# Four-round graph network with mean and max neighbour aggregation

A Trainium2 kernel in raw Bass, and a series of changes to it. Each change is traced through the code, then its result is given.

The kernel runs four rounds over 200000 edges and 12500 nodes: rounds 0 and 1 average neighbour rows, rounds 2 and 3 take maxima. GpSimd gathers edge rows from a DRAM table into an eight-slot ring, while some groups go through a `side` buffer filled by other queues. PE reduces each group with one-hot matmuls into PSUM (in rounds 2 and 3 it picks from running maxima that the DVE scanned), and the 128-column windows are merged into `comp`. A second phase walks 14 chunks of seven node tiles: ACT copies windows, PE transposes and spreads them, the DVE updates the nodes, and SP stores the next table. Raw semaphores order everything, and phase buffers share one SBUF `arena`.

## The inputs

The reference program's inputs, by name, type and shape:

~~~text
x: float32 [12500, 96]
src: int32 [200000]
dst: int32 [200000]
edge_attr_32: float32 [200000, 32]
L1_gnn_W1_msg: float32 [96, 96]
L1_gnn_W1_edge: float32 [32, 96]
L1_gnn_W1_root: float32 [96, 96]
L1_gnn_b1: float32 [96]
L1_gnn_W2_msg: float32 [96, 96]
L1_gnn_W2_edge: float32 [32, 96]
L1_gnn_W2_root: float32 [96, 96]
L1_gnn_b2: float32 [96]
~~~

## The kernel

This version passes the check below. Parts that the changes do not touch are left out, as marked.

~~~python
from contextlib import ExitStack
import numpy as np
import concourse.bass as bass
from concourse import mybir
F32 = mybir.dt.float32
BF16 = mybir.dt.bfloat16
I32 = mybir.dt.int32
U32 = mybir.dt.uint32
ALU = mybir.AluOpType
ACT = mybir.ActivationFunctionType
AXIS = mybir.AxisListType
P = 128
N, D = 12500, 96
E, DE = 200000, 32
GRP = 4
GROUPS = -(-E // (P * GRP))
COLS = GROUPS * GRP
SLOTS = P * COLS
RING = 8
UNIT = 4
HOTS = 4
SCANS = 4
PLAN = {r: {0: (15, 2), 1: (15, 3)} for r in (0, 1)} | {r: {0: (15, 0)} for r in (2, 3)}
SWEEPS = -(-GROUPS // RING)
LAST = GROUPS - (SWEEPS - 1) * RING
W = GRP * P
WHOLE = E // P
REST = E - P * WHOLE
SIDES = {r: {e: (SWEEPS - 1) // span for e, (span, _) in PLAN[r].items()} for r in PLAN}
ASIDE = {r: {(b + 1) * PLAN[r][e][0] * RING + PLAN[r][e][1]: (e, b) for e in PLAN[r] for b in range(SIDES[r][e])} for r in PLAN}
TILES = -(-N // P)
LEFT = N - (TILES - 1) * P
CHUNK = 7
CHUNKS = TILES // CHUNK
NPAD = P * TILES
X = D + 2
WIDE = NPAD + P
BIG = float(np.finfo(np.float32).max)
EPS = 1e-5
SLOPE = 0.01
ROUNDS = 4
ARENA = 10112
BANK = 512
PREP_START = 3
PREP_ALL = 17
PREP_MAX = 21
# ... lines 47 to 49 left out
assert 6 * COLS <= TILES * D and N < NPAD
def known(q):
    return isinstance(q, int)
def after(q, n):
    return q >= n if known(q) else True
def pipeline(engine, body, lag):
    first = 2 + lag + (2 + lag) % 2
    pairs = (CHUNKS - first - 1) // 2
    for k in range(first):
        body(k, k % 2)
    with engine.Fori(0, pairs) as i:
        for s in range(2):
            body(i * 2 + (first + s), s)
    for k in range(first + 2 * pairs, CHUNKS + lag):
        body(k, k % 2)
def has(k, lag):
    return 0 <= k - lag < CHUNKS if known(k) else True
def gnn(nc, x, srcs, cur, prev, nxt, cur_r, prev_r, eat, wm1, we1, wr1, b1, wm2, we2, wr2, b2, out):
    with ExitStack() as ctx:
        def sb(name, shape, dt=F32):
            return ctx.enter_context(nc.sbuf_tensor(name, shape, dt))
        def sem(name):
            return ctx.enter_context(nc.semaphore(name))
        def sems(name, of, slots=0):
            one = (lambda n: [sem(f"{n}_slot{s}") for s in range(slots)]) if slots else sem
            return {k: one(f"{name}_{k}") for k in of}
        flags = nc.dram_tensor("flags", (SLOTS,), F32).ap()
        tables = [nc.dram_tensor(f"table{r}", (NPAD, D), F32).ap() for r in range(ROUNDS)]
        comp = sb("comp", [X, WIDE])
        xs = sb("xs", [P, TILES * D])
        root = sb("root", [P, TILES * D])
        part = [root[:, k * COLS:(k + 1) * COLS] for k in range(6)]
        cur_i, prev_i, next_i = (part[k].bitcast(I32) for k in range(3))
        hi_i, relf = prev_i, part[1]
        node1, startf, endf = part[3:6]
        row_cur, row_prev, row_flag = part[0].bitcast(I32), part[1].bitcast(I32), part[2]
        src_sb = sb("src_sb", [P, COLS], U32)
        meta = sb("meta", [P, 3, COLS], BF16)
        base = sb("base", [1, COLS], I32)
        node_base = sb("node_base", [1, TILES], I32)
        base_f = sb("base_f", [1, TILES])
        counts = sb("counts", [1, TILES])
# ... lines 92 to 94 left out
        arena = sb("arena", [P, ARENA])
        def carve(at, shape, dt=F32, parts=P):
            n = int(np.prod(shape[1:]))
            w = n if dt == F32 else n // 2
            v = arena[0:parts, at:at + w]
            v = v if dt == F32 else v.bitcast(dt)
            names = "abcd"[:len(shape) - 1]
            if len(names) > 1:
                v = v.rearrange(f"p ({' '.join(names)}) -> p {' '.join(names)}",
                                **{c: m for c, m in zip(names, shape[1:])})
            return v, at + w
        hot, at = carve(0, [P, HOTS, GRP, P])
        tile_hot, at2 = carve(at, [P, HOTS, GRP, TILES], BF16)
        fe, at = carve(at, [P, 2, UNIT * W])
        run, at = carve(at, [D, SCANS, W], parts=D)
        runT, at = carve(at, [P, SCANS, GRP, D])
        assert max(at, at2) <= ARENA
        start_b, _ = carve(0, [P, COLS], BF16)
        win_c, at = carve(0, [P, 2, CHUNK, X])
        spread_c, at = carve(at, [P, 2, CHUNK, P])
        hbuf, at = carve(at, [P, 2, CHUNK, D])
        nout, at = carve(at, [P, 2, CHUNK, D])
        hT, at = carve(at, [D + 1, 2, CHUNK * P], parts=D + 1)
        tmp, at = carve(at, [P, CHUNK, D])
        win_f, at = carve(at, [X, 2, CHUNK, P], parts=X)
# ... lines 120 to 139 left out
        ps = ctx.enter_context(nc.psum_tensor("ps", [P, 8 * BANK], F32))
        WIN, ROWS, RUNT, COUNT = 0, 2 * BANK, 6 * BANK, 2 * BANK
        IDS = 4 * BANK
        ids = ps[:, IDS:IDS + P]
        TRANS, PROD = 2 * BANK, 4 * BANK
        SPREAD = {0: (4 * BANK, 6 * BANK), 1: (0, 0), 2: (0, 0), 3: (4 * BANK, 6 * BANK)}
        LAG_SPREAD = {0: 1, 1: 0, 2: 0, 3: 1}
        LAG_PROD = {1: 2, 2: 2}
        LAGS = {0: 1, 1: 3, 2: 3, 3: 1}
        POOL_HOTS = {0: 3, 1: 7, 2: 5, 3: 4}
        rounds, sums, maxima, projected = range(ROUNDS), (0, 1), (2, 3), (1, 2)
        s_dst, s_next, s_src, s_w = sem("dst_in"), sem("next_dst_in"), sem("src_in"), sem("weights_in")
        s_row, flag_row, s_flags = sem("dst_rows_in"), sem("flag_row_steps"), sem("flags_stored")
# ... lines 153 to 166 left out
        rows_ps, scanned = sems("rows_in_psum", maxima), sems("scanned", maxima)
        runT_ps, runT_sb = sems("running_transposed", maxima), sems("running_in_sbuf", maxima)
        wins = sems("windows_copied", rounds)
        win_ps, win_sb = sems("windows_transposed", rounds), sems("windows_in_sbuf", rounds)
        spread_1h, spread_ps = sems("spread_onehots_of_pool", rounds), sems("nodes_in_psum", rounds)
        spread_1h_dve = sems("spread_onehots_of_dve", [r for r in rounds if POOL_HOTS[r] < CHUNK])
        rel_ready, stepA = sems("node_rel_ready", rounds), sems("node_steps", rounds)
        stats_done, aggr_done, std_done = (sems(n, (0, 1)) for n in ("stats_done", "aggr_done", "std_done"))
        rstd_done, nbias_done, normed = (sems(n, (0, 1)) for n in ("rstd_done", "nbias_done", "normed"))
        ht_ps, ht_sb = sems("transposed", projected), sems("transposes_copied", projected)
        prod, root_sb = sems("products_ready", projected), sems("root_ready", projected)
        out_sb = sems("table_rows_ready", projected)
        tstored = sems("table_stored", rounds, 2)
        out_stored = sem("output_stored")
        STEPS = {0: 4, 1: 2, 2: 2, 3: 3}
        READ = {0: 3, 1: 1, 2: 1, 3: 1}
        def table_view(t, q):
            return t[bass.ds(q * (CHUNK * P), CHUNK * P), :].rearrange("(t p) d -> p t d", p=P)
        def chunk(buffer, q):
            return buffer[:, bass.ds(q * (CHUNK * D), CHUNK * D)].rearrange("p (t d) -> p t d", t=CHUNK)
        def came(r, slot):
            return 16 * sum(min(WHOLE - g * GRP, GRP) for k in range(r) for g in range(slot, GROUPS, RING) if g not in ASIDE[k])
        def sweeps(engine, r, body):
            marked = sorted({g // RING for g in ASIDE[r]})
            def passed(i):
                return {seat: sum(g // RING < i and g % RING == seat for g in ASIDE[r]) for _, seat in PLAN[r].values()}
            body(0, RING, passed(0), {})
            next_to = 1
            for at in marked + [SWEEPS - 1]:
                if next_to < at:
                    with engine.Fori(next_to, at) as i:
                        body(i, RING, passed(at), {})
                if at >= next_to:
                    body(at, RING if at < SWEEPS - 1 else LAST, passed(at), {g % RING: ASIDE[r][g] for g in ASIDE[r] if g // RING == at})
                next_to = at + 1
        def side_rows(engine, r, e, b, p):
            span, seat = PLAN[r][e]
            at = bass.ds(b * (span * RING * GRP) + (span * RING + seat) * GRP, GRP)
            for k, row in enumerate(numbers(engine.engine, src_sb[p:p + 1, at], N - 1)):
                engine.dma_start(side[p:p + 1, e, k, 0:D], tables[r][bass.ds(row, 1), :]).then_inc(side_in[r, e][k % 2], 16)
        def tail_rows(engine, r):
            for p in range(REST):
                row, = numbers(engine.engine, src_sb[p:p + 1, WHOLE:WHOLE + 1], N - 1)
                engine.dma_start(tail[p:p + 1, 0, 0:D], tables[r][bass.ds(row, 1), :]).then_inc(tail_in, 16)
        def side_sums(engine, r, e):
            for s in range(2):
                engine.wait_ge(tstored[r][s], 16 * (CHUNKS // 2))
            if e == 0:
                engine.wait_ge(prep, PREP_ALL)
                tail_rows(engine, r)
            span, seat = PLAN[r][e]
            with engine.Fori(0, SIDES[r][e]) as b:
                engine.wait_ge(picked[r], b * (span * RING) + (seat + 1))
                for p in range(P):
                    side_rows(engine, r, e, b, p)
        def numbers(engine, ap, most=NPAD):
            return nc.values_load_multi_w_load_instructions(
                ap, engines=[engine], min_val=0, max_val=most,
                skip_runtime_bounds_check_because="ranks are below the count of nodes")[1]
        block = ctx.enter_context(nc.Block())
        @block.sync
        def _(sp):
            sp.wait_ge(xpad, 1)
            def load_x(g):
                t0, t1 = 2 * CHUNK * g, min(2 * CHUNK * (g + 1), TILES - 1)
                sp.dma_start(xs[:, t0 * D:t1 * D].rearrange("p (t d) -> p t d", d=D),
                             x[t0 * P:t1 * P, :].rearrange("(t p) d -> p t d", p=P)).then_inc(s_x[g], 16)
                if t1 == TILES - 1:
                    sp.dma_start(xs[0:LEFT, t1 * D:], x[t1 * P:N, :]).then_inc(s_x[g], 16)
            for g in range(3):
                load_x(g)
            for q in range(CHUNKS):
                sp.wait_ge(normed[0], q + 1)
                sp.dma_start(table_view(tables[0], q), hbuf[:, q % 2]).then_inc(tstored[0][q % 2], 16)
                if q % 2 == 0 and 3 + q // 2 < CHUNKS // 2:
                    load_x(3 + q // 2)
                elif q == 8:
                    sp.dma_start(src_sb[:, :], srcs.bitcast(U32)).then_inc(s_src, 16)
                elif q == 9:
                    sp.dma_start(cur_i, cur).then_inc(s_dst, 16)
                elif q == 10:
                    sp.dma_start(prev_i, prev).then_inc(s_dst, 16)
            sp.dma_start(next_i, nxt).then_inc(s_next, 16)
            def store_table(r):
                with sp.Fori(0, CHUNKS // 2) as i:
                    for s in range(2):
                        if r == 0:
                            sp.wait_ge(stepA[0], (i * 2 + s) * STEPS[0] + READ[0])
                        else:
                            sp.wait_ge(out_sb[r], i * 2 + (s + 1))
                        sp.dma_start(table_view(tables[r + 1], i * 2 + s), nout[:, s]).then_inc(tstored[r + 1][s], 16)
            def load_units(r):
                def unit(i, u, n):
                    if after(i, 1):
                        sp.wait_ge(scanned[r], i * RING + (u * UNIT - UNIT))
                    at = bass.ds(i * (RING * W) + u * UNIT * W, n * W)
                    sp.dma_start(fe[0:D, u, 0:n * W],
                                 flags[at].rearrange("(a n) -> a n", a=1).to_broadcast([D, n * W])).then_inc(fe_in[r][u], 16)
                    sp.dma_start(fe[D:P, u, 0:n * W], eat[:, at]).then_inc(fe_in[r][u], 16)
                for s in range(2):
                    sp.wait_ge(tstored[r][s], 16 * (CHUNKS // 2))
                sp.wait_ge(root_sb[r - 1], CHUNKS)
                for u in range(2):
                    unit(0, u, UNIT)
                tail_rows(sp, r)
                span, seat = PLAN[r][0]
                units = 2 * span
                with sp.Fori(0, SIDES[r][0]) as b:
                    sp.wait_ge(rows_ps[r], b * (span * RING) + (seat + 1))
                    for t in range(units):
                        unit(b * span + (1 + t // 2), t % 2, UNIT)
                        for p in range(t * P // units, (t + 1) * P // units):
                            side_rows(sp, r, 0, b, p)
                with sp.Fori(SIDES[r][0] * span + 1, SWEEPS - 1) as i:
                    for u in range(2):
                        unit(i, u, UNIT)
                unit(SWEEPS - 1, 0, UNIT)
                unit(SWEEPS - 1, 1, LAST - UNIT)
            side_sums(sp, 0, 0)
            store_table(0)
            sp.dma_start(row_cur, cur_r).then_inc(s_row, 16)
            sp.dma_start(row_prev, prev_r).then_inc(s_row, 16)
            sp.wait_ge(flag_row, 3)
            sp.dma_start(flags.rearrange("(p k) -> p k", p=P), row_flag).then_inc(s_flags, 16)
            side_sums(sp, 1, 0)
            store_table(1)
            sp.wait_ge(s_flags, 16)
            load_units(2)
            store_table(2)
            load_units(3)
            with sp.Fori(0, CHUNKS - 1) as q:
                sp.wait_ge(stepA[3], q * STEPS[3] + STEPS[3])
                sp.dma_start(table_view(out, q), chunk(xs, q)).then_inc(out_stored, 16)
            sp.wait_ge(stepA[3], CHUNKS * STEPS[3])
            t0 = TILES - CHUNK
            sp.dma_start(out[t0 * P:(TILES - 1) * P, :].rearrange("(t p) d -> p t d", p=P),
                         xs[:, t0 * D:(TILES - 1) * D].rearrange("p (t d) -> p t d", d=D)).then_inc(out_stored, 16)
            sp.dma_start(out[(TILES - 1) * P:N, :], xs[0:LEFT, (TILES - 1) * D:]).then_inc(out_stored, 16)
            sp.wait_ge(out_stored, 16 * (CHUNKS + 1))
        @block.gpsimd
        def _(pool):
            pool.memset(ident[:], 0.0).then_inc(const, 1)
            pool.memset(ident_b[:], 0.0).then_inc(const, 1)
            pool.memset(upto_b[:], 1.0).then_inc(const, 1)
            pool.memset(ones_b[:], 1.0).then_inc(const, 1)
            pool.wait_ge(const, 4)
            for eye in (ident, ident_b):
                pool.affine_select(out=eye[:], in_=eye[:], compare_op=ALU.not_equal, fill=1.0, base=0,
                                   pattern=[[-1, P]], channel_multiplier=1).then_inc(const, 1)
            pool.affine_select(out=upto_b[:], in_=upto_b[:], compare_op=ALU.is_ge, fill=0.0, base=0,
                               pattern=[[1, P]], channel_multiplier=-1).then_inc(const, 1)
            pool.wait_ge(const, 7)
            pool.affine_select(out=upto_b[:], in_=upto_b[:], compare_op=ALU.is_gt, fill=0.0, base=0,
                               pattern=[[0, P]], channel_multiplier=1).then_inc(const, 1)
            for to, w, step, first in ((iota_0, P, 1, 0), (iota_1, P, 1, 1), (iota_b, P, 1, 0), (tile_at, TILES, P, 0)):
                pool.iota(to[:], pattern=[[step, w]], base=first, channel_multiplier=0,
                          allow_small_or_imprecise_dtypes=True).then_inc(const, 1)
            pool.memset(comp[:], 0.0).then_inc(cleared, 1)
            pool.wait_ge(s_src, 16)
            for r in range(ROUNDS):
                for s in range(2):
                    pool.wait_ge(tstored[r][s], 16 * (CHUNKS // 2))
                used = picked[r] if r in sums else rows_ps[r]
                for g in range(GROUPS):
                    if g in ASIDE[r]:
                        continue
                    if g >= RING:
                        pool.wait_ge(used, (g - RING if g - RING not in ASIDE[r] else g - 2 * RING) + 1)
                    for j in range(GRP):
                        c = g * GRP + j
                        if c >= WHOLE:
                            continue
                        pool.indirect_dma_start(rows[:, g % RING, j, 0:D], None, tables[r][:, :],
                                                bass.IndirectOffsetOnAxis(src_sb[:, c:c + 1], 0)
                                                ).then_inc(landed[g % RING], 16)
                pool.wait_ge(folded[r], COLS)
                def spread(k, s):
                    if not has(k, 0):
                        return
                    pool.wait_ge(rel_ready[r], k + 1)
                    if after(k, 2):
                        pool.wait_ge(spread_ps[r], k - 1)
                    pool.sem_inc(pool_go, 1)
                    for j in range(POOL_HOTS[r]):
                        pool.tensor_scalar(spread_c[:, s, j, :], iota_1[:, :], rel_c[:, s, j:j + 1],
                                           None, ALU.is_equal).then_inc(spread_1h[r], 1)
                pipeline(pool, spread, 0)
        @block.scalar
        def _(act):
# ... lines 356 to 361 left out
            def deviation(k, q, s):
                act.wait_ge(aggr_done[k], q * CHUNK + CHUNK)
                if after(q, 2):
                    act.wait_ge(rstd_done[k], q - 1)
                act.activation(std[:, s], mv[:, s, :, 1], ACT.Sqrt, bias=eps[:, 0:1]).then_inc(std_done[k], 1)
            def norm(k, q, s):
                act.wait_ge(nbias_done[k], q + 1)
                if after(q, 2):
                    if k == 0:
                        act.wait_ge(tstored[0][s], (q // 2) * 16)
                    else:
                        act.wait_ge(ht_ps[1], q - 1)
                for j in range(CHUNK):
                    m = act.activation(hbuf[:, s, j, :], xs[:, bass.ds(q * (CHUNK * D) + j * D, D)], ACT.Relu,
                                       bias=nbias[:, s, j:j + 1], scale=rstd[:, s, j:j + 1])
                m.then_inc(normed[k], 1)
# ... lines 378 to 382 left out
            for r in range(ROUNDS):
                def copy_running(g, slot):
                    act.wait_ge(runT_ps[r], g + 1)
                    if after(g, SCANS):
                        act.wait_ge(picked[r], g - (SCANS - 1))
                    act.copy(runT[:, slot % SCANS].rearrange("p k d -> p (k d)"),
                             ps[:, RUNT + slot % 2 * BANK:RUNT + slot % 2 * BANK + GRP * D]).then_inc(runT_sb[r], 1)
                def windows(g, slot):
                    act.wait_ge(picked[r], g + 1)
                    for j, at in enumerate(numbers(act.engine, base[0:1, bass.ds(g * GRP, GRP)])):
                        if not (known(g) and g == 0 and j == 0):
                            act.wait_ge(folded[r], g * GRP + j)
                        act.copy(comp[0:D, bass.ds(at, P)], ps[0:D, WIN + slot % 2 * BANK + j * P:WIN + slot % 2 * BANK + (j + 1) * P]
                                 ).then_inc(folded[r], 1)
                def extract(i, n, seen, here):
                    for j in range(n):
                        g = i * RING + j
                        if after(g, 1):
                            copy_running(g - 1, j - 1)
                        if after(g, 2):
                            windows(g - 2, j - 2)
                if r:
                    act.wait_ge(win_sb[r - 1], CHUNKS)
                    act.wait_ge(stepA[r - 1], CHUNKS * STEPS[r - 1])
                    if r - 1 in projected:
                        act.wait_ge(root_sb[r - 1], CHUNKS)
                else:
                    act.wait_ge(const, 12)
                    act.wait_ge(prep, PREP_ALL)
                act.copy(ids, iota_b[:, :]).then_inc(ids_placed, 1)
                if r in sums:
                    act.wait_ge(s_src, 16)
# ... lines 415 to 417 left out
                    copy_running(GROUPS - 1, LAST - 1)
                    windows(GROUPS - 2, LAST - 2)
                    windows(GROUPS - 1, LAST - 1)
                if r == 0:
                    act.wait_ge(count_steps, 4)
                ahead = 1 if r == 1 else 2
                def starts_of(k):
                    return numbers(act.engine, node_base[0:1, bass.ds(k * CHUNK, CHUNK)])
                def windows_of(k, s, starts):
                    w = X if r == 0 else D
                    if after(k, 2):
                        act.wait_ge(win_ps[r], k - 1)
                    for j, at in enumerate(starts):
                        act.copy(win_f[0:w, s, j, :], comp[0:w, bass.ds(at, P)]).then_inc(wins[r], 1)
                def stage_rel(k, s):
                    if after(k, 2):
                        act.wait_ge(spread_1h[r], (k - 1) * POOL_HOTS[r])
                        if r in spread_1h_dve:
                            act.wait_ge(spread_1h_dve[r], (k - 1) * (CHUNK - POOL_HOTS[r]))
                    act.copy(rel_c[:, s], node_rel[:, bass.ds(k * CHUNK, CHUNK)]).then_inc(rel_ready[r], 1)
                def nodes(k, s):
                    if known(k) and k == 0:
                        if r:
                            stage_rel(0, 0)
                        first = starts_of(0)
                        act.wait_ge(folded[r], COLS)
                        windows_of(0, 0, first)
                        if ahead == 2:
                            windows_of(1, 1, starts_of(1))
                    if has(k, 0):
                        act.wait_ge(win_ps[r], k + 1)
                        if after(k, 2):
                            act.wait_ge(spread_ps[r], k - 1)
                        w = X if r == 0 else D
                        act.copy(win_c[:, s, :, 0:w], ps[:, 0:CHUNK * P].rearrange("p (t c) -> p t c", c=P)[:, :, 0:w]
                                 ).then_inc(win_sb[r], 1)
                    if r in projected and has(k, LAG_PROD[r] + 1):
                        q, qs = k - LAG_PROD[r] - 1, (s + LAG_PROD[r] + 1) % 2
                        act.wait_ge(prod[r], q + 1)
                        if after(q, 2):
                            act.wait_ge(tstored[r + 1][qs], (q - qs) * 8)
                        pv = ps[:, PROD:PROD + CHUNK * 256].rearrange("p (t c) -> p t c", c=256)
                        act.copy(nout[:, qs], pv[:, :, 0:D]).then_inc(out_sb[r], 1)
                        rv = pv[:, :, D:2 * D]
                        if known(q) and q == CHUNKS - 1:
                            act.wait_ge(prod[r], CHUNKS + 1)
                            rv = ps[:, SPREAD[r][qs]:SPREAD[r][qs] + CHUNK * P].rearrange("p (t c) -> p t c", c=P)[:, :, 0:D]
                        act.copy(chunk(root, q), rv).then_inc(root_sb[r], 1)
                    if r == 1 and has(k, 1):
                        deviation(1, k - 1, 1 - s)
                    if not known(k) or k + 1 < CHUNKS:
                        if r:
                            stage_rel(k + 1, 1 - s)
                    if not known(k) or k + ahead < CHUNKS:
                        windows_of(k + ahead, (s + ahead) % 2, starts_of(k + ahead))
                    if r == 1 and has(k, 1):
                        norm(1, k - 1, 1 - s)
                pipeline(act, nodes, LAGS[r])
        @block.tensor
        def _(pe):
            pe.wait_ge(const, 12)
# ... lines 479 to 486 left out
            for r in range(ROUNDS):
                def gathered(g, i, j, seen, here):
                    if j in here:
                        e, b = here[j]
# ... lines 491 to 500 left out
                    return got
                def sum_windows(i, n, seen, here):
                    w = X if r == 0 else D
                    for j in range(n):
# ... lines 505 to 516 left out
                        if r == 0:
                            pe.wait_ge(tile_ready, g + 1)
                            last = known(g) and g == GROUPS - 1
                            pe.matmul(ps[0:1, COUNT:COUNT + GRP * TILES], ones_b[:, :],
                                      tile_hot[:, j % HOTS].rearrange("p k t -> p (k t)"),
                                      start=(known(g) and g == 0), stop=last, skip_group_check=True).then_inc(counted, 1)
                def rows_of(i, g, slot, seen, here):
                    u, q = slot // UNIT, slot % UNIT
                    if q == 0:
# ... lines 526 to 535 left out
                def back(g, slot):
                    pe.wait_ge(scanned[r], g + 1)
                    if after(g, 2):
                        pe.wait_ge(runT_sb[r], g - 1)
                    for k in range(GRP):
                        at = RUNT + slot % 2 * BANK + k * D
                        m = pe.transpose(ps[:, at:at + D], run[:, slot % SCANS, k * P:(k + 1) * P], ident[0:D, 0:D])
                    m.then_inc(runT_ps[r], 1)
                def pick(g, slot):
                    pe.wait_ge(runT_sb[r], g + 1)
                    pe.wait_ge(hot_ready[r], g + 1)
                    if after(g, 2):
                        pe.wait_ge(folded[r], g * GRP - GRP)
                    for k in range(GRP):
                        at = WIN + slot % 2 * BANK + k * P
                        m = pe.matmul(ps[0:D, at:at + P], runT[:, slot % SCANS, k, :], hot[:, slot % HOTS, k, :],
                                      start=True, stop=True)
                    m.then_inc(picked[r], 1)
                def max_windows(i, n, seen, here):
                    for j in range(n):
                        g = i * RING + j
# ... lines 557 to 564 left out
                else:
                    if r == 2:
                        pe.wait_ge(s_w, 16 * 8)
                    sweeps(pe, r, max_windows)
                    back(GROUPS - 1, LAST - 1)
                    pick(GROUPS - 2, LAST - 2)
                    pick(GROUPS - 1, LAST - 1)
                pe.wait_ge(folded[r], COLS)
                w = X if r == 0 else D
                lag = LAG_SPREAD[r]
                def nodes(k, s):
                    if has(k, 0):
                        pe.wait_ge(wins[r], k * CHUNK + CHUNK)
                        if after(k, 1):
                            pe.wait_ge(win_sb[r], k)
                            if lag == 0:
                                pe.wait_ge(stepA[r], (k - 1) * STEPS[r] + READ[r])
                        for j in range(CHUNK):
                            m = pe.transpose(ps[:, j * P:j * P + w], win_f[0:w, s, j, :], ident[0:w, 0:w])
                        m.then_inc(win_ps[r], 1)
                    if r in projected and has(k, LAG_PROD[r]):
                        q, qs = k - LAG_PROD[r], (s + LAG_PROD[r]) % 2
                        if r == 1:
                            pe.wait_ge(normed[1], q + 1)
                        else:
                            pe.wait_ge(stepA[2], q * STEPS[2] + STEPS[2])
                        if after(q, 1):
                            pe.wait_ge(ht_sb[r], q)
                        for j in range(CHUNK):
                            m = pe.transpose(ps[0:D, TRANS + j * P:TRANS + (j + 1) * P], hbuf[:, qs, j, :], ident[:, :])
                        m.then_inc(ht_ps[r], 1)
                    if has(k, lag):
                        q, qs = k - lag, (s + lag) % 2
                        pe.wait_ge(win_sb[r], q + 1)
                        pe.wait_ge(spread_1h[r], q * POOL_HOTS[r] + POOL_HOTS[r])
                        if r in spread_1h_dve:
                            pe.wait_ge(spread_1h_dve[r], q * (CHUNK - POOL_HOTS[r]) + (CHUNK - POOL_HOTS[r]))
                        if lag and after(q, 2):
                            pe.wait_ge(stepA[r], (q - 2) * STEPS[r] + READ[r])
                        at_spread = SPREAD[r][qs]
                        for j in range(CHUNK):
                            m = pe.matmul(ps[:, at_spread + j * P:at_spread + j * P + w], spread_c[:, qs, j, :],
                                          win_c[:, qs, j, 0:w], start=True, stop=True)
                        m.then_inc(spread_ps[r], 1)
                    if r in projected and has(k, LAG_PROD[r]):
                        q, qs = k - LAG_PROD[r], (s + LAG_PROD[r]) % 2
                        pe.wait_ge(ht_sb[r], q + 1)
                        if after(q, 1):
                            pe.wait_ge(root_sb[r], q)
                        elif r == 1:
                            pe.wait_ge(s_w, 16 * 8)
                        last = known(q) and q == CHUNKS - 1
                        cols = D if last else 2 * D
                        for j in range(CHUNK):
                            m = pe.matmul(ps[:, PROD + 256 * j:PROD + 256 * j + cols], hT[:, qs, j * P:(j + 1) * P],
                                          wcat[:, r - 1, 0:cols], start=True, stop=True)
                        m.then_inc(prod[r], 1)
                        if last:
                            pe.wait_ge(stepA[r], q * STEPS[r] + READ[r])
                            at_spread = SPREAD[r][qs]
                            for j in range(CHUNK):
                                m = pe.matmul(ps[:, at_spread + j * P:at_spread + j * P + D], hT[:, qs, j * P:(j + 1) * P],
                                              wcat[:, r - 1, D:2 * D], start=True, stop=True)
                            m.then_inc(prod[r], 1)
                pipeline(pe, nodes, LAGS[r])
        @block.vector
        def _(dve):
            steps = [0]
            def step(ins):
                steps[0] += 1
                ins.then_inc(prep, 1)
                dve.wait_ge(prep, steps[0])
            dve.memset(wcat[:], 0.0).then_inc(dveinit, 1)
            dve.memset(xs[LEFT // 32 * 32:P, (TILES - 1) * D:], 0.0).then_inc(xpad, 1)
            step(dve.memset(eps[:], EPS))
            def stats_of(k, q, s):
# ... lines 641 to 651 left out
            def invert(k, q, s):
                dve.wait_ge(std_done[k], q + 1)
                if after(q, 2):
                    dve.wait_ge(normed[k], q - 1)
                dve.reciprocal(rstd[:, s], std[:, s]).then_inc(rstd_done[k], 1)
                dve.wait_ge(rstd_done[k], q + 1)
                dve.scalar_tensor_tensor(nbias[:, s], mv[:, s, :, 0], -1.0, rstd[:, s], ALU.mult,
                                         ALU.mult).then_inc(nbias_done[k], 1)
            for q in range(CHUNKS + 1):
                if q < CHUNKS:
                    if q % 2 == 0:
                        dve.wait_ge(s_x[q // 2], 32 if q == CHUNKS - 2 else 16)
                    stats_of(0, q, q % 2)
                if q:
                    invert(0, q - 1, (q - 1) % 2)
            dve.wait_ge(s_dst, 32)
            step(dve.tensor_tensor(startf, cur_i, prev_i, ALU.not_equal))
            step(dve.tensor_copy(start_b[:], startf))
# ... lines 670 to 689 left out
            for r in range(ROUNDS):
# ... lines 691 to 702 left out
                def fold(g, slot):
                    w = X if r == 0 else D
                    dve.wait_ge(picked[r], g + 1)
                    for j, at in enumerate(numbers(dve.engine, base[0:1, bass.ds(g * GRP, GRP)])):
# ... lines 707 to 709 left out
                        of = WIN + slot % 2 * BANK + j * P
                        dve.tensor_tensor(win, win, ps[0:w, of:of + P], ALU.add).then_inc(folded[r], 1)
                def scan(i, g, slot):
                    if slot % UNIT == 0:
# ... lines 714 to 723 left out
                    dve.tensor_tensor_scan(run[:, slot % SCANS], fe[0:D, slot // UNIT, q * W:(q + 1) * W],
                                           ps[0:D, ROWS + slot % 2 * BANK:ROWS + slot % 2 * BANK + W], initial,
                                           ALU.min, ALU.max).then_inc(scanned[r], 1)
                def stage_ids(g, j, here):
                    if after(g, RING):
                        dve.wait_ge(picked[0], g - (RING - 1))
                    to = side[:, here[j][0]] if j in here else rows[:, j]
                    dve.tensor_copy(to[:, :, D + 1], node1[:, bass.ds(g * GRP, GRP)]).then_inc(ids_ready, 1)
                def add_windows(i, n, seen, here):
                    for j in range(n):
                        g = i * RING + j
# ... lines 735 to 738 left out
                        fold(g, j)
                def run_maxima(i, n, seen, here):
                    for j in range(n):
                        g = i * RING + j
                        scan(i, g, j)
                        hots(g, j)
                for s in range(2):
                    dve.wait_ge(tstored[r][s], 16 * (CHUNKS // 2))
                dve.wait_ge(ids_placed, r + 1)
                if r in sums:
# ... lines 749 to 760 left out
                if r == 1:
# ... lines 762 to 764 left out
                    dve.wait_ge(s_row, 32)
                    dve.tensor_tensor(row_flag, row_cur, row_prev, ALU.not_equal).then_inc(flag_row, 1)
                    dve.wait_ge(flag_row, 1)
                    dve.tensor_scalar(row_flag, row_flag, -2.0, 1.0, ALU.mult, ALU.add).then_inc(flag_row, 1)
                    dve.wait_ge(flag_row, 2)
                    dve.tensor_scalar(row_flag, row_flag, BIG, None, ALU.mult).then_inc(flag_row, 1)
                sweeps(dve, r, add_windows if r in sums else run_maxima)
                if r == 0:
                    dve.wait_ge(counted, GROUPS)
                    count = ps[0:1, COUNT:COUNT + GRP * TILES].rearrange("p (k t) -> p t k", k=GRP)
                    dve.tensor_reduce(counts[:], count, AXIS.X, ALU.add).then_inc(count_steps, 1)
                    dve.wait_ge(count_steps, 1)
                    dve.tensor_tensor_scan(base_f[:], iota_1[0:1, 0:1].to_broadcast([1, TILES]), counts[:], 0.0,
                                           ALU.mult, ALU.add).then_inc(count_steps, 1)
                    dve.wait_ge(count_steps, 2)
                    dve.tensor_tensor(base_f[:], base_f[:], counts[:], ALU.subtract).then_inc(count_steps, 1)
                    dve.wait_ge(count_steps, 3)
                    dve.tensor_copy(node_base[:], base_f[:]).then_inc(count_steps, 1)
                dve.wait_ge(folded[r], COLS)
                lag = LAG_SPREAD[r]
                if r in projected:
                    dve.memset(hT[D:D + 1], 1.0).then_inc(dve_go, 1)
                def spread_of(k, s):
                    dve.wait_ge(rel_ready[r], k + 1)
                    if after(k, 2):
                        dve.wait_ge(spread_ps[r], k - 1)
                    for j in range(POOL_HOTS[r], CHUNK):
                        dve.tensor_scalar(spread_c[:, s, j, :], iota_1[:, :], rel_c[:, s, j:j + 1],
                                          None, ALU.is_equal).then_inc(spread_1h_dve[r], 1)
                def nodes(k, s):
                    if r == 0 and has(k, 0):
                        dve.wait_ge(win_sb[0], k + 1)
                        if after(k, 2):
                            dve.wait_ge(spread_1h[0], (k - 1) * POOL_HOTS[0])
                            dve.wait_ge(spread_1h_dve[0], (k - 1) * (CHUNK - POOL_HOTS[0]))
                        at = bass.ds(k * CHUNK, CHUNK)
                        dve.tensor_tensor(rel_c[:, s], win_c[:, s, :, D + 1], tile_at[:, at],
                                          ALU.subtract).then_inc(rel_ready[0], 1)
                        dve.tensor_tensor(node_rel[:, at], win_c[:, s, :, D + 1], tile_at[:, at],
                                          ALU.subtract).then_inc(dve_go, 1)
                    if r in projected and has(k, LAG_PROD[r]):
                        q, qs = k - LAG_PROD[r], (s + LAG_PROD[r]) % 2
                        dve.wait_ge(ht_ps[r], q + 1)
                        if after(q, 2):
                            dve.wait_ge(prod[r], q - 1)
                        dve.tensor_copy(hT[0:D, qs, :], ps[0:D, TRANS:TRANS + CHUNK * P]).then_inc(ht_sb[r], 1)
                    if r == 1 and has(k, 1):
                        invert(1, k - 1, 1 - s)
# ... lines 813 to 824 left out
                    def a(ins, done):
                        ins.then_inc(stepA[r], 1)
                        if done < n:
                            dve.wait_ge(stepA[r], q * n + done)
                    dve.wait_ge(spread_ps[r], q + 1)
                    sv = ps[:, SPREAD[r][qs]:SPREAD[r][qs] + CHUNK * P].rearrange("p (t c) -> p t c", c=P)
                    agg, here = sv[:, :, 0:D], chunk(xs, q)
                    at = bass.ds(q * CHUNK, CHUNK)
                    by = scale[:, at].unsqueeze(2).to_broadcast([P, CHUNK, D])
                    if after(q, 1):
                        dve.wait_ge(stepA[r], q * n)
                    if r == 0:
                        a(dve.tensor_scalar(scale[:, at], sv[:, :, D], 1.0, None, ALU.max), 1)
                        dve.sem_inc(dve_go, 1)
                        a(dve.reciprocal(scale[:, at], scale[:, at]), 2)
                        if after(q, 2):
                            dve.wait_ge(tstored[1][qs], (q - qs) * 8)
                        a(dve.tensor_tensor(nout[:, qs], agg, by, ALU.mult), 3)
                        a(dve.scalar_tensor_tensor(here, nout[:, qs], 0.5, here, ALU.mult, ALU.add), 4)
                    elif r == 1:
                        a(dve.tensor_tensor(tmp[:], agg, by, ALU.mult), 1)
                        a(dve.scalar_tensor_tensor(here, tmp[:], 0.5, here, ALU.mult, ALU.add), 2)
                        dve.wait_ge(stepA[1], q * n + n)
                        stats_of(1, q, qs)
                    else:
                        if not after(q, 1):
                            dve.wait_ge(root_sb[r - 1], CHUNKS)
# ... lines 852 to 858 left out
_INS = ["x", "srcs", "cur", "prev", "nxt", "cur_r", "prev_r", "eat", "W1_msg", "W1_edge", "W1_root", "b1",
        "W2_msg", "W2_edge", "W2_root", "b2"]
def kernel(x, src, dst, edge_attr_32, L1_gnn_W1_msg, L1_gnn_W1_edge, L1_gnn_W1_root, L1_gnn_b1,
# ... lines 862 to 864 left out
    def by_batch(v):
        return np.ascontiguousarray(v.reshape(COLS, P).T)
# ... lines 867 to 876 left out
    for name, value in zip(_INS, values):
        a = np.ascontiguousarray(value)
        arrays[f"in_{name}"] = a
        args.append(nc.dram_tensor(f"in_{name}", a.shape, mybir.dt.from_np(a.dtype), kind="ExternalInput").ap())
    args.append(nc.dram_tensor("out_0", (N, D), F32, kind="ExternalOutput").ap())
# ... lines 882 to 885 left out
~~~

## The check

Each version is built for the chip and then run in the instruction-level simulator with its race detector on. The run must end, and the outputs must be finite and agree with the reference within bounds. A version can fail by a data race (a PSUM bank conflict among them), a semaphore race, a deadlock, NaN or inf, wrong values, a read of memory that it has not written, or a refusal by the build. The simulator fills memory that was never written with NaN and refuses most reads of bytes that still belong to an earlier tile.

## Change 1, to the kernel above

~~~diff
--- before.py
+++ after.py
@@ -143,6 +143,8 @@
         ids = ps[:, IDS:IDS + P]
         TRANS, PROD = 2 * BANK, 4 * BANK
         SPREAD = {0: (4 * BANK, 6 * BANK), 1: (0, 0), 2: (0, 0), 3: (4 * BANK, 6 * BANK)}
+        TURNED = {r: ((0, 2 * BANK) if r in (0, 3) else (0, 0)) for r in range(ROUNDS)}
+        PE_LAG = {0: 2, 1: 0, 2: 0, 3: 2}
         LAG_SPREAD = {0: 1, 1: 0, 2: 0, 3: 1}
         LAG_PROD = {1: 2, 2: 2}
         LAGS = {0: 1, 1: 3, 2: 3, 3: 1}
@@ -170,6 +172,7 @@
         win_ps, win_sb = sems("windows_transposed", rounds), sems("windows_in_sbuf", rounds)
         spread_1h, spread_ps = sems("spread_onehots_of_pool", rounds), sems("nodes_in_psum", rounds)
         spread_1h_dve = sems("spread_onehots_of_dve", [r for r in rounds if POOL_HOTS[r] < CHUNK])
+        rel_kept = sem("node_rel_kept")
         rel_ready, stepA = sems("node_rel_ready", rounds), sems("node_steps", rounds)
         stats_done, aggr_done, std_done = (sems(n, (0, 1)) for n in ("stats_done", "aggr_done", "std_done"))
         rstd_done, nbias_done, normed = (sems(n, (0, 1)) for n in ("rstd_done", "nbias_done", "normed"))
@@ -449,7 +452,7 @@
                         if after(k, 2):
                             act.wait_ge(spread_ps[r], k - 1)
                         w = X if r == 0 else D
-                        act.copy(win_c[:, s, :, 0:w], ps[:, 0:CHUNK * P].rearrange("p (t c) -> p t c", c=P)[:, :, 0:w]
+                        act.copy(win_c[:, s, :, 0:w], ps[:, TURNED[r][s]:TURNED[r][s] + CHUNK * P].rearrange("p (t c) -> p t c", c=P)[:, :, 0:w]
                                  ).then_inc(win_sb[r], 1)
                     if r in projected and has(k, LAG_PROD[r] + 1):
                         q, qs = k - LAG_PROD[r] - 1, (s + LAG_PROD[r] + 1) % 2
@@ -571,16 +574,20 @@
                     pick(GROUPS - 1, LAST - 1)
                 pe.wait_ge(folded[r], COLS)
                 w = X if r == 0 else D
-                lag = LAG_SPREAD[r]
+                lag = PE_LAG[r]
                 def nodes(k, s):
                     if has(k, 0):
                         pe.wait_ge(wins[r], k * CHUNK + CHUNK)
-                        if after(k, 1):
+                        if lag == 0 and after(k, 1):
                             pe.wait_ge(win_sb[r], k)
-                            if lag == 0:
-                                pe.wait_ge(stepA[r], (k - 1) * STEPS[r] + READ[r])
+                            pe.wait_ge(stepA[r], (k - 1) * STEPS[r] + READ[r])
+                        elif lag and after(k, 2):
+                            pe.wait_ge(win_sb[r], k - 1)
+                            if r == 0:
+                                pe.wait_ge(rel_kept, k - 1)
                         for j in range(CHUNK):
-                            m = pe.transpose(ps[:, j * P:j * P + w], win_f[0:w, s, j, :], ident[0:w, 0:w])
+                            at = TURNED[r][s] + j * P
+                            m = pe.transpose(ps[:, at:at + w], win_f[0:w, s, j, :], ident[0:w, 0:w])
                         m.then_inc(win_ps[r], 1)
                     if r in projected and has(k, LAG_PROD[r]):
                         q, qs = k - LAG_PROD[r], (s + LAG_PROD[r]) % 2
@@ -626,7 +633,7 @@
                                 m = pe.matmul(ps[:, at_spread + j * P:at_spread + j * P + D], hT[:, qs, j * P:(j + 1) * P],
                                               wcat[:, r - 1, D:2 * D], start=True, stop=True)
                             m.then_inc(prod[r], 1)
-                pipeline(pe, nodes, LAGS[r])
+                pipeline(pe, nodes, max(LAGS[r], PE_LAG[r]))
         @block.vector
         def _(dve):
             steps = [0]
@@ -793,15 +800,16 @@
                                           None, ALU.is_equal).then_inc(spread_1h_dve[r], 1)
                 def nodes(k, s):
                     if r == 0 and has(k, 0):
-                        dve.wait_ge(win_sb[0], k + 1)
+                        dve.wait_ge(win_ps[0], k + 1)
+                        ranked_ids = ps[:, TURNED[0][s]:TURNED[0][s] + CHUNK * P].rearrange("p (t c) -> p t c", c=P)[:, :, D + 1]
                         if after(k, 2):
                             dve.wait_ge(spread_1h[0], (k - 1) * POOL_HOTS[0])
                             dve.wait_ge(spread_1h_dve[0], (k - 1) * (CHUNK - POOL_HOTS[0]))
                         at = bass.ds(k * CHUNK, CHUNK)
-                        dve.tensor_tensor(rel_c[:, s], win_c[:, s, :, D + 1], tile_at[:, at],
+                        dve.tensor_tensor(rel_c[:, s], ranked_ids, tile_at[:, at],
                                           ALU.subtract).then_inc(rel_ready[0], 1)
-                        dve.tensor_tensor(node_rel[:, at], win_c[:, s, :, D + 1], tile_at[:, at],
-                                          ALU.subtract).then_inc(dve_go, 1)
+                        dve.tensor_tensor(node_rel[:, at], ranked_ids, tile_at[:, at],
+                                          ALU.subtract).then_inc(rel_kept, 1)
                     if r in projected and has(k, LAG_PROD[r]):
                         q, qs = k - LAG_PROD[r], (s + LAG_PROD[r]) % 2
                         dve.wait_ge(ht_ps[r], q + 1)
~~~

In rounds 0 and 3 the window transposes alternate between two PSUM regions given by `TURNED`, with spread matmuls lagging by `PE_LAG`, and round 0 computes `rel_c` and `node_rel` directly from PSUM. Two things are to be checked: whether `win_sb` and `rel_kept` hold each `TURNED` slot until both its readers finish, and whether the ACT and DVE reads released by `win_ps` can share its banks.

`TURNED[0]` is `(0, 2 * BANK)`, and seven tiles of 128 columns span 896 columns, so even chunks fill PSUM banks 0 and 1 and odd chunks banks 2 and 3. From k = 2, before transposing chunk k, PE waits until `win_sb[r]` and, in round 0, `rel_kept` reach `k - 1`. The ACT copy and the DVE's `node_rel` subtraction each add one per chunk, which covers chunk k-2, the slot's last occupant. `rel_c` precedes `node_rel` on the DVE's FIFO queue. Each slot is held until its readers finish.

At k = 0, ACT passes `act.wait_ge(win_ps[r], k + 1)` and copies columns 0 to 97 of every tile into `win_c`. The DVE passes `dve.wait_ge(win_ps[0], k + 1)` and reads `ranked_ids`, column 97 of the same tiles. One PE increment opens both. ACT's wait on `spread_ps[r]` is skipped under `after(k, 2)`, and `rel_kept` holds back only PE. The copy and the `node_rel` subtraction therefore read bank 0 unordered, on all partitions. The Trainium skill's PSUM page counts two engines reading one bank and quadrant together as a collision that can return wrong data.

Verdict: it fails with a data race.

Result: the version failed with a data race.

~~~text
PsumBankConflict: PSUM bank conflict (core 0): Activation READ(ps) and the earlier DVE READ(ps) both use PSUM bank 0, partitions 0-31, and nothing orders them: the earlier instruction is DVE instruction #2990 and engine Activation is only synchronized with DVE instructions through #2988. Two engines may not access one 2048-byte PSUM bank within the same 32-partition quadrant at the same time, reads included and whether or not their bytes overlap (here partitions 0-127 on DVE and 0-127 on Activation): the bank is one single-ported RAM per partition and the hardware does not arbitrate. On trn2 the NEFF runs to completion and NRT reports TRAINIUM_NC_ERROR_TYPE_PSUM_COLLISION (NRT_EXEC_COMPLETED_WITH_ERR, code 1004), a colliding read can return corrupted data and a colliding Activation or DVE write is mostly dropped; measured for every pairing of a PE write, an Activation read or write and a DVE read or write in one block, clean across quadrants and across banks. Order the two with a semaphore wait, or put them on different banks. (neuron-cc's scheduler fences such pairs, in a pass concourse does not run; Tile serializes the accesses to each PSUM bank.)
[cut]
~~~

## Change 2, to the kernel above

~~~diff
--- before.py
+++ after.py
@@ -20,7 +20,7 @@
 UNIT = 4
 HOTS = 4
 SCANS = 4
-PLAN = {r: {0: (15, 2), 1: (15, 3)} for r in (0, 1)} | {r: {0: (15, 0)} for r in (2, 3)}
+PLAN = {r: {0: (9, 2), 1: (9, 3)} for r in (0, 1)} | {r: {0: (9, 0)} for r in (2, 3)}
 SWEEPS = -(-GROUPS // RING)
 LAST = GROUPS - (SWEEPS - 1) * RING
 W = GRP * P
@@ -240,12 +240,10 @@
                 sp.dma_start(table_view(tables[0], q), hbuf[:, q % 2]).then_inc(tstored[0][q % 2], 16)
                 if q % 2 == 0 and 3 + q // 2 < CHUNKS // 2:
                     load_x(3 + q // 2)
-                elif q == 8:
+                elif q == 1:
                     sp.dma_start(src_sb[:, :], srcs.bitcast(U32)).then_inc(s_src, 16)
-                elif q == 9:
-                    sp.dma_start(cur_i, cur).then_inc(s_dst, 16)
-                elif q == 10:
-                    sp.dma_start(prev_i, prev).then_inc(s_dst, 16)
+            sp.dma_start(cur_i, cur).then_inc(s_dst, 16)
+            sp.dma_start(prev_i, prev).then_inc(s_dst, 16)
             sp.dma_start(next_i, nxt).then_inc(s_next, 16)
             def store_table(r):
                 with sp.Fori(0, CHUNKS // 2) as i:
@@ -444,6 +442,8 @@
                         windows_of(0, 0, first)
                         if ahead == 2:
                             windows_of(1, 1, starts_of(1))
+                    if not known(k) or k + ahead < CHUNKS:
+                        coming = starts_of(k + ahead)
                     if has(k, 0):
                         act.wait_ge(win_ps[r], k + 1)
                         if after(k, 2):
@@ -469,7 +469,7 @@
                         if r:
                             stage_rel(k + 1, 1 - s)
                     if not known(k) or k + ahead < CHUNKS:
-                        windows_of(k + ahead, (s + ahead) % 2, starts_of(k + ahead))
+                        windows_of(k + ahead, (s + ahead) % 2, coming)
                     if r == 1 and has(k, 1):
                         norm(1, k - 1, 1 - s)
                 pipeline(act, nodes, LAGS[r])
~~~

The change shortens the side-gather span in `PLAN` from 15 sweeps to 9, moves the `srcs`, `cur` and `prev` loads, and reads the window starts into `coming` earlier in ACT's `nodes`. Two things are to be checked: whether every group in `ASIDE` gets its rows in a free `side` slot without a circular wait, and whether `coming` holds the right starts until `windows_of` uses them.

`SIDES` becomes 48 // 9 = 5. In rounds 0 and 1 the side groups are 74, 146, 218, 290, 362 for e = 0 and their successors for e = 1; in rounds 2 and 3 they are 72, 144, 216, 288, 360. Before refilling slot e for block b, `side_sums` waits for `picked[r]` to reach `b * (span * RING) + (seat + 1)`, so group 72b + seat is finished: from b = 1 it is the slot's last user, and for b = 0 the wait on `tstored[r]` has already closed any earlier round. In rounds 2 and 3 `load_units` waits for `rows_ps[r]` at the same count. The rows serve group 72(b+1) + seat, 72 groups later.

In `load_units`, 18 units deal out rows 0 to 127 once. The last asks for `scanned[r]` at 72(b+1), meaning groups 0 to 72(b+1) - 1, and the group being fed is not among them. Every slot is free and no circle forms.

`coming` reads `node_base`, whose writing in round 0 ends with the fourth `count_steps` increment, awaited by `act.wait_ge(count_steps, 4)`. Read and use stand under the same guard, `not known(k) or k + ahead < CHUNKS`, in one call of `nodes`. Between them lie copies, `deviation` and `stage_rel`, none of which calls `numbers`. The seven starts stay right.

Verdict: it passes the check.

Result: the version passed the check.

## Change 3, to the kernel above

~~~diff
--- before.py
+++ after.py
@@ -143,6 +143,8 @@
         ids = ps[:, IDS:IDS + P]
         TRANS, PROD = 2 * BANK, 4 * BANK
         SPREAD = {0: (4 * BANK, 6 * BANK), 1: (0, 0), 2: (0, 0), 3: (4 * BANK, 6 * BANK)}
+        TURNED = {r: ((0, 2 * BANK) if r in (0, 3) else (0, 0)) for r in range(ROUNDS)}
+        PE_LAG = {0: 2, 1: 0, 2: 0, 3: 2}
         LAG_SPREAD = {0: 1, 1: 0, 2: 0, 3: 1}
         LAG_PROD = {1: 2, 2: 2}
         LAGS = {0: 1, 1: 3, 2: 3, 3: 1}
@@ -449,7 +451,7 @@
                         if after(k, 2):
                             act.wait_ge(spread_ps[r], k - 1)
                         w = X if r == 0 else D
-                        act.copy(win_c[:, s, :, 0:w], ps[:, 0:CHUNK * P].rearrange("p (t c) -> p t c", c=P)[:, :, 0:w]
+                        act.copy(win_c[:, s, :, 0:w], ps[:, TURNED[r][s]:TURNED[r][s] + CHUNK * P].rearrange("p (t c) -> p t c", c=P)[:, :, 0:w]
                                  ).then_inc(win_sb[r], 1)
                     if r in projected and has(k, LAG_PROD[r] + 1):
                         q, qs = k - LAG_PROD[r] - 1, (s + LAG_PROD[r] + 1) % 2
@@ -571,16 +573,18 @@
                     pick(GROUPS - 1, LAST - 1)
                 pe.wait_ge(folded[r], COLS)
                 w = X if r == 0 else D
-                lag = LAG_SPREAD[r]
+                lag = PE_LAG[r]
                 def nodes(k, s):
                     if has(k, 0):
                         pe.wait_ge(wins[r], k * CHUNK + CHUNK)
-                        if after(k, 1):
+                        if lag == 0 and after(k, 1):
                             pe.wait_ge(win_sb[r], k)
-                            if lag == 0:
-                                pe.wait_ge(stepA[r], (k - 1) * STEPS[r] + READ[r])
+                            pe.wait_ge(stepA[r], (k - 1) * STEPS[r] + READ[r])
+                        elif lag and after(k, 2):
+                            pe.wait_ge(win_sb[r], k - 1)
                         for j in range(CHUNK):
-                            m = pe.transpose(ps[:, j * P:j * P + w], win_f[0:w, s, j, :], ident[0:w, 0:w])
+                            at = TURNED[r][s] + j * P
+                            m = pe.transpose(ps[:, at:at + w], win_f[0:w, s, j, :], ident[0:w, 0:w])
                         m.then_inc(win_ps[r], 1)
                     if r in projected and has(k, LAG_PROD[r]):
                         q, qs = k - LAG_PROD[r], (s + LAG_PROD[r]) % 2
@@ -626,7 +630,7 @@
                                 m = pe.matmul(ps[:, at_spread + j * P:at_spread + j * P + D], hT[:, qs, j * P:(j + 1) * P],
                                               wcat[:, r - 1, D:2 * D], start=True, stop=True)
                             m.then_inc(prod[r], 1)
-                pipeline(pe, nodes, LAGS[r])
+                pipeline(pe, nodes, max(LAGS[r], PE_LAG[r]))
         @block.vector
         def _(dve):
             steps = [0]
~~~

In rounds 0 and 3 the window transposes alternate between two PSUM regions given by `TURNED`, and the tensor engine's spread matmuls trail them by two chunks under `PE_LAG`. Two things are to be checked: whether waiting for `win_sb[r]` at `k - 1` protects each `TURNED` slot and its earlier contents, and whether the two-chunk lag leaves no circular wait among `spread_ps`, `win_sb` and `stepA`.

In rounds 0 and 3, slot 0 of `TURNED` covers banks 0 and 1, slot 1 banks 2 and 3, and `SPREAD` uses banks 4 to 7. The reader of a transposed slot is ACT's copy into `win_c`, which adds one to `win_sb[r]`. From k = 2, `win_sb[r]` at `k - 1` covers chunk k-2, the slot's previous occupant.

Older contents are finished too. `folded[r]` at 1564 closes the windows in banks 0 and 1. Round 0's counts in bank 2 are read before `count_steps` reaches 4, which ACT awaits before supplying `wins`. Round 3's bank 2 and 3 rows are scanned before `back(GROUPS - 1, LAST - 1)` passes its wait. Each slot is protected.

At step k, PE needs ACT's windows for chunk k and copy of chunk k-2, both from ACT step k-2 or the prologue. Spreading q = k-2 needs `stepA` for chunk k-4, whose spread PE issued at step k-2. ACT step k needs `spread_ps[r]` at k-1, from PE step k. Every loop through these waits leads back to an earlier step, and `pipeline` with lag 2 runs k = 0 to 15, spreading chunks 0 to 13.

Verdict: it passes the check.

Result: the version passed the check.
